# A change to a kernel

A Trainium2 kernel in raw Bass for eight cores. Each change is traced through the code before it is run; then its result is given, and at the end why.

## The inputs

From the reference program:

~~~python
kernel_name = 'mk_prb_d1_jaxref_1024_0112c8'
def setup_inputs(seed: int = 0):
    np.random.seed(seed)
    _w = jnp.asarray
    def _L0_attn_setup():
        import jax, jax.numpy as jnp
        import numpy as np
        B, T = (4, 2048)
        D_MODEL = 1024
        N_HEADS = 8
        HEAD_DIM = 256
        KV_LRANK = 64
        def _orthogonalize_per_head(w):
            chunks = w.reshape(N_HEADS, HEAD_DIM, D_MODEL)
            def ns(m):
                A = m @ m.T
                Bm = 1.5 * jnp.eye(HEAD_DIM, dtype=m.dtype) - 0.5 * A
                return Bm @ m
            return jax.vmap(ns)(chunks).reshape(w.shape)
        key = jax.random.key(seed)
        ks = jax.random.split(key, 6)
        def lin(k, out_dim, in_dim):
            bound = 1.0 / np.sqrt(in_dim)
            return jax.random.uniform(k, (out_dim, in_dim), jnp.float32, -bound, bound)
        Wq = _orthogonalize_per_head(lin(ks[0], N_HEADS * HEAD_DIM, D_MODEL))
        return {'x': jax.random.normal(ks[1], (B, T, D_MODEL), jnp.float32), 'Wq': Wq, 'Wkv_down': lin(ks[2], KV_LRANK, D_MODEL), 'Wk_up': lin(ks[3], N_HEADS * HEAD_DIM, KV_LRANK), 'Wv_up': lin(ks[4], N_HEADS * HEAD_DIM, KV_LRANK), 'Wo': lin(ks[5], D_MODEL, N_HEADS * HEAD_DIM)}
    _L0_attn_in = _L0_attn_setup()
    def _L0_ffn_setup():
        import jax, jax.numpy as jnp
        import numpy as np
        BLOCK = 16
        _GRID = jnp.array([0.0, 0.5, 1.0, 1.5, 2.0, 3.0, 4.0, 6.0], dtype=jnp.float32)
        _MID = jnp.array([0.25, 0.75, 1.25, 1.75, 2.5, 3.5, 5.0], dtype=jnp.float32)
        def fp4_quant_dequant(x):
            shape = x.shape
            xb = x.reshape(shape[:-1] + (shape[-1] // BLOCK, BLOCK))
            scale = jnp.max(jnp.abs(xb), axis=-1, keepdims=True) / 6.0
            scale = jnp.maximum(scale, jnp.float32(1e-12))
            xn = xb / scale
            idx = jnp.searchsorted(_MID, jnp.abs(xn))
            q = _GRID[idx] * jnp.sign(xn) * scale
            return q.reshape(shape)
        def fp4_linear(x, w):
            xq = fp4_quant_dequant(x)
            wq = fp4_quant_dequant(w)
            return jnp.einsum('bsk,nk->bsn', xq, wq)
        key = jax.random.key(seed)
        k1, k2, k3, k4 = jax.random.split(key, 4)
        H, I = (1024, 2816)
        x = jax.random.normal(k1, (4, 4096, H), dtype=jnp.float32)
        w_gate = jax.random.normal(k2, (I, H), dtype=jnp.float32) * 0.02
        w_up = jax.random.normal(k3, (I, H), dtype=jnp.float32) * 0.02
        w_down = jax.random.normal(k4, (H, I), dtype=jnp.float32) * 0.02
        return {'x': x, 'w_gate': w_gate, 'w_up': w_up, 'w_down': w_down}
    _L0_ffn_in = _L0_ffn_setup()
    _d = {
        "L0_attn_x": _L0_attn_in["x"],
        "L0_attn_Wq": _L0_attn_in["Wq"],
        "L0_attn_Wkv_down": _L0_attn_in["Wkv_down"],
        "L0_attn_Wk_up": _L0_attn_in["Wk_up"],
        "L0_attn_Wv_up": _L0_attn_in["Wv_up"],
        "L0_attn_Wo": _L0_attn_in["Wo"],
        "L0_ffn_w_gate": _L0_ffn_in["w_gate"],
        "L0_ffn_w_up": _L0_ffn_in["w_up"],
        "L0_ffn_w_down": _L0_ffn_in["w_down"],
    }
    _x0 = _d["L0_attn_x"]
    _d["L0_attn_x"] = jax.random.normal(jax.random.fold_in(jax.random.key(seed), 1), (4, 4096, 1024), dtype=_x0.dtype)
    del _x0
    return _d
~~~

## The kernel

This version passes the check below. Parts that the changes do not touch are left out, as marked.

~~~python
import numpy as np
import contextlib
import concourse.bass as bass
import concourse.mybir as mybir
from concourse.bass_utils import run_bass_kernel_spmd
F32 = mybir.dt.float32
BF16 = mybir.dt.bfloat16
AF = mybir.ActivationFunctionType
ALU = mybir.AluOpType
AX = mybir.AxisListType
D = 1024
TC = 2048
# ... lines 13 to 15 left out
LR = 64
IF = 2816
KC = D // 128
SCALE = 1.0 / 16.0
BOUND2 = (SCALE * 1.02) ** 2
GRID = 2.0 ** 19
SIX = 6.0 * GRID
KADD = 12.5 * 2.0 ** 38
# ... lines 24 to 46 stand in the diff
    if _i >= 1 and _i + 1 < 16:
        UNITS.append(("x", ORD[_i + 1], 0, D))
    UNITS += [("h", _i, c0, cl) for c0, cl in HGR]
NU = len(UNITS)
UNIT_OF = {u[:3]: k for k, u in enumerate(UNITS)}
EVENTS = [(it, c) for it in range(16) for c in range(32)]
NE = len(EVENTS)
def mains_before(job):
    return sum({"K": 1, "Q": 1, "W": 2}.get(b[0], 0) for b in JOBS[:JOBS.index(job)])
def norms_before(job):
    return sum(1 for b in JOBS[:JOBS.index(job)] if b[0] in "KQ")
# ... lines 58 to 67 stand in the diff
    return k == NU - 1 or (UNITS[k][:1] == ("h",) and UNITS[k][2] == HGR[2][0] and UNITS[k + 1][0] == "h")
class Count:
    def __init__(self):
        self.n = 0
# ... lines 72 to 74 left out
def build_program():
    nc = bass.Bass("TRN2", target_bir_lowering=False, dynamic_dma_scratch_size=8192)
    x_tok = nc.dram_tensor("x_tok", [16, 128, 2, D], F32, kind="ExternalInput").ap()
    Wq = nc.dram_tensor("Wq", [8, 128, 2, D], F32, kind="ExternalInput").ap()
    WkvT2 = nc.dram_tensor("WkvT2", [128, KC * 2 * LR], F32, kind="ExternalInput").ap()
    Wku = nc.dram_tensor("Wku", [128, 16 * LR], F32, kind="ExternalInput").ap()
    Wvu = nc.dram_tensor("Wvu", [128, 16 * LR], F32, kind="ExternalInput").ap()
    WoT = nc.dram_tensor("WoT", [4, 128, 4, D], F32, kind="ExternalInput").ap()
    Wg = nc.dram_tensor("Wg", [IF, D], F32, kind="ExternalInput").ap()
    Wu = nc.dram_tensor("Wu", [IF, D], F32, kind="ExternalInput").ap()
    Wd = nc.dram_tensor("Wd", [D, IF], F32, kind="ExternalInput").ap()
    constD = nc.dram_tensor("constD", [128, 168], F32, kind="ExternalInput").ap()
    o_out = nc.dram_tensor("o_out", [TC, D], F32, kind="ExternalOutput").ap()
    xq_scr = nc.dram_tensor("xq_scr", [TC, D], BF16, kind="Internal").ap()
    sums_scr = nc.dram_tensor("sums_scr", [16, 1024], F32, kind="Internal").ap()
    rcp_scr = nc.dram_tensor("rcp_scr", [16, 1024], F32, kind="Internal").ap()
    es = contextlib.ExitStack()
    def sem(name):
        return es.enter_context(nc.semaphore(name))
    def sems(name, n):
        return [sem(f"{name}{i}") for i in range(n)]
    def at(name, shape, dt, off):
        return nc.alloc_sbuf_tensor_at(name, shape, dt, offset=off)
# ... lines 98 to 102 left out
    xr = [at(f"xr{i}", [128, 2, D], F32, R0 + 65536 + 8192 * i if i < 3 else R1 + 8192 * (i - 3)) for i in range(7)]
    WdT = at("WdT", [128, 22, D], BF16, R1)
    WoB = at("WoB", [128, 16, D], BF16, R1)
    Wku_b = at("Wku_b", [128, 16 * LR], BF16, R1 + 32768)
    Wvu_b = at("Wvu_b", [128, 16, LR], BF16, R1 + 32768)
    Wab = at("Wab", [128, 4, KC, 128], BF16, R1 + 34816)
    Wkv_b = at("Wkv_b", [128, KC * 128], BF16, R1 + 43008)
    R2 = R1 + 45056
    latT2 = at("latT2", [128, TB], BF16, R2)
    latN = at("latN", [128, 32 * 128], BF16, R2 + 8192)
    hqT = [at(f"hqT{i}", [128, 22, 128], BF16, R2 + 5632 * i) for i in range(2)]
    gs = [at(f"gs{i}", [128, 512], F32, R2 + 11264 + 2048 * i) for i in range(2)]
    R3 = R2 + 16640
# ... lines 116 to 122 stand in the diff
    P = [at(f"P{i}", [128, D], BF16, R4 + 18432 + 2048 * i) for i in range(4)]
    xnb = [at(f"xnb{i}", [128, D], BF16, R4 + 18432 + 2048 * i) for i in range(4)]
    xo = [at(f"xo{i}", [128, D], F32, R4 + 18432 + 4096 * i) for i in range(2)]
    sraw = at("sraw", [128, 512], F32, R4 + 26624)
    hqo = wqo + [at("hqo2", [128, D], BF16, R4 + 28672)]
    st = [at(f"st{i}", [128, 2, 2, 6], F32, R4 + 26624 + 96 * i) for i in range(2)]
# ... lines 129 to 135 stand in the diff
    bs = at("bs", [128, 1], F32, R4 + 27360)
    diag = at("diag", [128, 8], F32, R4 + 27392)
    rbc = at("rbc", [128, 512], F32, R4 + 28672)
    sq = [at(f"sq{i}", [128, 512], BF16, R4 + 28672 + 1024 * i) for i in range(2)]
    xqT = [at(f"xqT{i}", [128, KC, 128], BF16, R4 + (30720, 26624)[i]) for i in range(2)]
    const = at("const", [128, 168], F32, R4 + 30720)
    ident = at("ident", [128, 128], BF16, R4 + 31392)
    sel = at("sel", [128, 32], BF16, R4 + 31648)
# ... lines 144 to 150 stand in the diff
    bm2 = at("bm2", [128, 64, 2], F32, R5 + 320)
    bmgs = [at(f"bmg{i}", [128, 64], F32, (R5 + 832, R5 + 1088, R5 + 1536)[i]) for i in range(3)]
    rcp = at("rcp", [128, 64], F32, R2 + 16384)
    rs = at("rs", [128, 2, 8], F32, R5 + 1344)
    rrs = at("rrs", [128, 2, 8], F32, R5 + 1408)
    ps = es.enter_context(nc.psum_tensor("ps", [128, 8, 512], F32))
    psT = ps.bitcast(BF16)
    d_const, d_wkv, d_wku, d_wvu = [sem(n) for n in ("d_const", "d_wkv", "d_wku", "d_wvu")]
    d_x = sems("d_x", 7)
    d_xl, d_sl = sem("d_xl"), sem("d_sl")
    d_latn = sems("d_latn", 8)
    s_cast, s_wcast, s_qmax, s_kmax = [sem(n) for n in ("cast", "wcast", "qmax", "kmax")]
    d_woj = sems("d_woj", 4)
    d_win = sems("d_win", 3)
# ... lines 165 to 172 left out
    s_main, s_mainev, s_wab, s_wabev, s_sq, s_nrm = [
        sem(n) for n in ("main", "mainev", "wab", "wabev", "sq", "nrm")]
    s_b2, s_bs, s_diag, s_bb, s_negb = [sem(n) for n in ("b2", "bs", "diag", "bb", "negb")]
    s_sco, s_exp, s_av, s_sev, s_rec, s_ctx, s_vo, s_voev = [
        sem(n) for n in ("sco", "exp", "av", "sev", "rec", "ctx", "vo", "voev")]
    s_dv, s_w, s_mp, s_ma, s_q, s_f, s_xn = [sem(n) for n in ("dv", "w", "mp", "ma", "q", "f", "xn")]
    s_gu, s_sil, s_h, s_dn, s_out = [sem(n) for n in ("gu", "sil", "h", "dn", "out")]
    def tokens(t):
        return x_tok[t // 2, :, t % 2, :]
    def pair_landed(p):
        m = LOAD_OF[("x", p)]
        return d_x[m % 7], 16 * (m // 7 + 1)
    def unit_rows(k):
        kind, i, c0, cl = UNITS[k]
        if kind == "x":
            return tokens(i)
        return {"g": Wg, "u": Wu, "d": Wd}[kind][i * 128:(i + 1) * 128, c0:c0 + cl]
    def out_of(k):
        if k < KF:
            return wqo[k % 2], d_qo[k % 2], 16 * (k // 2)
        return hqo[(k - KF) % 3], d_ho[(k - KF) % 3], 16 * ((k - KF) // 3)
# ... lines 194 to 196 left out
    with nc.Block() as blk:
        @blk.sync
        def _(e):
            def load_part(m):
                kind, i = LOADS[m]
                if m >= 7:
                    before, b = LOADS[m - 7]
                    if before == "w":
# ... lines 205 to 212 stand in the diff
                    e.dma_start(out=xr[m % 7][:, :, :], in_=x_tok[i]).then_inc(d_x[m % 7], 16)
                else:
                    e.dma_start(out=xr[m % 7][:, 0, :], in_=tokens(30)).then_inc(d_x[m % 7], 16)
                    e.dma_start(out=xr[m % 7][:, 1, :], in_=tokens(31)).then_inc(d_xl, 16)
            def load(k):
                if k > 2:
                    e.wait_ge(s_q, k - 2)
                e.dma_start(out=win[k % 3][:, 0:UNITS[k][3]], in_=unit_rows(k)).then_inc(d_win[k % 3], 16)
            def put(k):
                kind, i, c0, cl = UNITS[k]
                e.wait_ge(s_f, k + 1)
                buf, done, _ = out_of(k)
                if kind == "x":
                    e.dma_start(out=xq_scr[i * 128:(i + 1) * 128, :], in_=buf[:, :]).then_inc(done, 16)
                    return
                if kind == "g":
                    dst = WgT[:, :, i * 128:(i + 1) * 128]
                elif kind == "u":
                    dst = WuT[:, :, i * 128:(i + 1) * 128]
                elif kind == "d":
                    dst = WdT[:, c0 // 128:(c0 + cl) // 128, i * 128:(i + 1) * 128]
                else:
                    dst = hqT[i % 2][:, c0 // 128:(c0 + cl) // 128, :]
                e.dma_start(out=dst, in_=buf[:, 0:cl], transpose=True).then_inc(done, 16)
            def lat_transpose(c):
                e.wait_ge(s_mainev, mains_before(f"K{KLAST[c]}") + 1)
                e.dma_start(out=latN[:, c * 512:(c + 1) * 512].rearrange("p (k m) -> p k m", m=128)[:, :, 64:128],
                            in_=latT2[0:64, c * 512:(c + 1) * 512], transpose=True).then_inc(d_latn[c], 16)
            def load_xqT(i):
                t = ORD[i]
                _, done, before = out_of(UNIT_OF[("x", t, 0)])
                e.wait_ge(done, before + 16)
                e.dma_start(out=xqT[i % 2][:, :, :], in_=xq_scr[t * 128:(t + 1) * 128, :], transpose=True).then_inc(d_xqT[i % 2], 16)
            e.dma_start(out=const[:], in_=constD).then_inc(d_const, 16)
            for m in range(len(LOADS)):
                load_part(m)
# ... lines 249 to 273 stand in the diff
                put(k)
            e.wait_ge(d_sum, 32 * 16)
            load_xqT(1)
            e.wait_ge(s_av, 512)
            for k in range(KF, NU):
                kind, i, c0, _ = UNITS[k]
                if kind == "h" and c0 == 0 and i >= 2:
                    e.wait_ge(s_dn, i - 1)
# ... lines 282 to 290 stand in the diff
        @blk.gpsimd
        def _(e):
            e.memset(powr[:, 0:2], -0.5).then_inc(s_prep, 1)
            e.memset(powr[:, 2:4], 0.5).then_inc(s_prep, 1)
# ... lines 295 to 298 left out
            def rescale(k):
                F = UNITS[k][3]
# ... lines 301 to 305 left out
                e.tensor_tensor(out=dst[:, 0:F].rearrange("p (b w) -> p b w", w=16),
                                in0=Mb[k % 2][:, 0:F].rearrange("p (b w) -> p b w", w=16),
                                in1=bmg(k)[:, 0:NB].unsqueeze(2).broadcast_to([128, NB, 16]),
                                op=ALU.mult).then_inc(s_f, 1)
            def normal(k, src):
                c = UNITS[k][1]
                e.tensor_scalar(out=win[k % 3][:, :], in0=src, scalar1=nmr[:, c:c + 1], scalar2=rstd[:, c:c + 1],
                                op0=ALU.add, op1=ALU.mult).then_inc(s_xn, 1)
            e.wait_ge(s_prep, 6)
            def inverse_deviation(n, c0, cl):
                c = slice(c0, c0 + cl)
                e.wait_ge(s_mv, n + 1)
                e.tensor_scalar(out=sd[:, c], in0=mv[:, c, 1], scalar1=1e-5, scalar2=1.0, op0=ALU.add,
                                op1=ALU.mult).then_inc(s_sd, 1)
                e.tensor_scalar(out=nmr[:, c], in0=mv[:, c, 0], scalar1=-1.0, scalar2=1.0, op0=ALU.mult,
                                op1=ALU.mult).then_inc(s_nm, 1)
                e.wait_ge(s_sd, n + 1)
                e.tensor_tensor(out=rstd[:, c], in0=sd[:, c], in1=powr[:, 0:cl], op=ALU.pow).then_inc(s_rs, 1)
                e.wait_ge(s_nm, n + 1)
                e.wait_ge(s_rs, n + 1)
            def apply(t):
                if t >= 4:
                    e.wait_ge(s_tr, t - 3)
# ... lines 329 to 351 stand in the diff
            e.wait_ge(s_b2, 1)
            e.tensor_tensor(out=bs[:, :], in0=b2[:, :], in1=powr[:, 2:3], op=ALU.pow).then_inc(s_bs, 1)
            e.wait_ge(s_main, N_MAIN)
# ... lines 355 to 373 left out
                    e.wait_ge(s_ctx, it)
                e.dma_start(out=rbc[0:64, :], in_=rcp_scr[it:it + 1, 0:512].broadcast_to([64, 512])).then_inc(d_rbc, 16)
                e.dma_start(out=rbc[64:128, :], in_=rcp_scr[it:it + 1, 512:1024].broadcast_to([64, 512])).then_inc(d_rbc, 16)
# ... lines 377 to 383 stand in the diff
                for step, k in enumerate(att_units(it)):
                    if it >= 1 and step == 0:
# ... lines 386 to 391 stand in the diff
                    if it >= 1 and step == 1:
                        inverse_spread(it - 1)
            sums_out(15)
# ... lines 395 to 398 left out
            def load_xo(i):
                if i >= 2:
                    e.wait_ge(d_st[i % 2], 16 * (i // 2))
                e.dma_start(out=xo[i % 2][:, :], in_=tokens(ORD[i])).then_inc(d_xo[i % 2], 16)
            def store(i):
                t = ORD[i]
# ... lines 405 to 408 left out
            for k in (KF - 2, KF - 1):
                e.wait_ge(out_of(k)[1], out_of(k)[2] + 16)
            for k in range(KF, NU):
                kind, i, c0, _ = UNITS[k]
                if k == KF + 2:
                    e.wait_ge(s_ctx, 16)
                if not at_once(k):
                    e.wait_ge(s_w, k + 2)
                rescale(k)
                if kind == "h" and c0 == 0 and i >= 2:
                    store(i - 2)
                if kind == "h" and c0 == HGR[1][0] and i >= 2:
                    load_xo(i)
                if kind == "h" and c0 == 0 and k + 3 < NU and UNITS[k + 3][0] == "x":
                    e.wait_ge(d_win[k % 3], 16 * (loads_before(k + 3) + 1))
                    normal(k + 3, win[k % 3][:, :])
            store(14)
            e.wait_ge(s_out, 16)
            e.dma_start(out=o_out[ORD[15] * 128:(ORD[15] + 1) * 128, 0:512], in_=xo[1][:, 0:512]).then_inc(d_st[1], 16)
# ... lines 428 to 430 left out
        def _(e):
# ... lines 432 to 440 left out
            def norm(job):
                r = norms_before(job)
                e.wait_ge(s_sq, r + 1)
                if job[0] == "K":
                    ci = int(job[1:])
                    if 2 <= ci < 8:
                        e.wait_ge(s_kmax, ci - 1)
                    c0, cl = KCH[ci]
                    s0 = c0 % 512
                    e.matmul(ps[:, KBANK[ci], s0:s0 + cl], selk[:, :], sq[r % 2][:, 0:cl],
                             start=True, stop=True).then_inc(s_nrm, 1)
                else:
                    j, g = int(job[1]), QGROUP_OF[job]
                    if g >= 2:
                        e.wait_ge(s_qmax, g - 1)
                    e.matmul(ps[32 * j:32 * j + 32, 4 + g % 2, :], sel[:, :], sq[r % 2][:, :],
                             start=True, stop=True).then_inc(s_nrm, 1)
            def main(job, w, c0, cl):
                n = mains_before(job)
                if n >= 2:
                    e.wait_ge(s_mainev, n - 1)
                for kc in range(KC):
                    mm = e.matmul(ps[:, n % 2, 0:cl], w(kc), xnT[:, kc, c0:c0 + cl],
                                  start=(kc == 0), stop=(kc == KC - 1))
# ... lines 465 to 470 stand in the diff
                        e.wait_ge(s_mainev, n + half - 1)
                    for kc in range(4 * half, 4 * half + 4):
                        for a in range(2):
                            m0 = (kc % 4) * 128 + a * 64
# ... lines 475 to 495 stand in the diff
                    wab(job)
                if job[0] == "Q":
                    j, qc = int(job[1]), int(job[2])
                    e.wait_ge(s_mainev, mains_before(f"W{j}") + 2)
                    e.wait_ge(s_trev, 4 * qc + 4)
                    main(job, lambda kc: Wab[:, j, kc, :], 512 * qc, 512)
# ... lines 502 to 505 left out
            def scores(ev):
                it, c = EVENTS[ev]
                qc, j = it // 4, it % 4
                for a in range(2):
                    r = slice(64 * a, 64 * a + 64)
                    mm = e.matmul(ps[:, 2 * (ev % 2) + a, :], latT2[r, c * 128:(c + 1) * 128],
                                  qT[r, j, qc * 512:(qc + 1) * 512], start=True, stop=True)
                mm.then_inc(s_sco, 1)
            def wvo(it, n, m):
                j, b = VO_AT[it], 4 + 2 * ((it + 1) % 2)
                if n == 0 and m == 0:
                    e.wait_ge(d_wvu, 16)
                    e.wait_ge(d_woj[j], 16)
                    e.wait_ge(s_ctx, it)
                for h in range(2):
                    hc = (2 * j + h) * 2 + m
                    mm = e.matmul(ps[h * 64:(h + 1) * 64, b + n, :], Wvu_b[:, hc, :],
                                  WoB[:, hc, n * 512:(n + 1) * 512], start=(m == 0), stop=(m == 1))
                if n == 1 and m == 1:
                    mm.then_inc(s_vo, 1)
            def context(ev):
# ... lines 527 to 529 left out
                if c == 0 and it - 1 in VO_AT:
                    e.wait_ge(s_voev, VO_AT[it - 1] + 1)
# ... lines 532 to 534 left out
                for n, w0 in enumerate((c * 128 + 64, c * 128)):
                    for a in range(2):
                        mm = e.matmul(ps[64 * a:64 * a + 64, b + n, :], latN[:, w0:w0 + 64],
# ... lines 538 to 543 left out
            e.matmul(ps[:, 6, 0:8], ones[:, :], diag[:, :], start=True, stop=True).then_inc(s_bb, 1)
            for ev in range(2, NE + 2):
                e.wait_ge(s_exp, ev - 1)
                if ev < NE:
# ... lines 548 to 555 stand in the diff
                    cg = 6 * t + ci
                    if cg == 2:
                        e.wait_ge(s_ctx, 15)
# ... lines 559 to 561 left out
                    for kc in range(KC):
                        e.matmul(ps[:, b, 0:cl], xqT[t % 2][:, kc, :], WgT[:, kc, c0:c0 + cl],
                                 start=(kc == 0), stop=(kc == KC - 1))
                    for kc in range(KC):
                        mm = e.matmul(ps[:, b + 1, 0:cl], xqT[t % 2][:, kc, :], WuT[:, kc, c0:c0 + cl],
                                      start=(kc == 0), stop=(kc == KC - 1))
                    mm.then_inc(s_gu, 1)
            def down(i):
                t = ORD[i]
# ... lines 571 to 574 left out
                for j in range(4):
                    for n in range(2):
                        e.matmul(ps[:, 6 + n, :], qT[:, j, t * 128:(t + 1) * 128],
                                 Wvo[:, j, n * 512:(n + 1) * 512], start=(j == 0), stop=False)
                for c in range(22):
                    if c in (0, 8, 16):
                        _, done, before = out_of(UNIT_OF[("h", i, c * 128)])
                        e.wait_ge(done, before + 16)
                    for n in range(2):
                        mm = e.matmul(ps[:, 6 + n, :], hqT[i % 2][:, c, :],
                                      WdT[:, c, n * 512:(n + 1) * 512], start=False, stop=(c == 21))
                mm.then_inc(s_dn, 1)
            def last_down():
                t = ORD[15]
                e.wait_ge(s_h, 94)
                for j in range(4):
                    for n in range(2):
                        e.matmul(ps[:, n, :], qT[:, j, t * 128:(t + 1) * 128],
# ... lines 593 to 602 left out
                for n in range(2):
                    for c in range(16, 22):
                        mm = e.matmul(ps[:, n, :], hqT[1][:, c, :], WdT[:, c, n * 512:(n + 1) * 512],
# ... lines 606 to 609 left out
            for t in range(16):
                gate_up(t)
                if t == 1:
                    for k in (KF - 2, KF - 1):
# ... lines 614 to 618 left out
        def _(e):
            e.preload_act_table(AF.Exp)
            def evict_t(p):
                for t in (2 * p, 2 * p + 1):
                    e.wait_ge(s_tr, t + 1)
                    e.activation(out=xnT[:, :, t * 128:(t + 1) * 128],
                                 in_=psT[:, 2 + t % 2, :].rearrange("p (c n) -> p c n", c=KC),
                                 func=AF.Identity).then_inc(s_trev, 1)
            def evict_main(job, dst, cl):
                n, r = mains_before(job), norms_before(job)
                src = ps[:, n % 2, 0:cl]
                e.wait_ge(s_main, n + 1)
# ... lines 631 to 633 left out
                e.activation(out=dst, in_=src, func=AF.Identity).then_inc(s_mainev, 1)
            def evict_wab(job):
                n, j = mains_before(job), int(job[1])
                for half in range(2):
# ... lines 638 to 668 stand in the diff
                    j, qc = int(job[1]), int(job[2])
                    evict_main(job, qT[:, j, qc * 512:(qc + 1) * 512], 512)
            e.wait_ge(s_negb, 1)
            for ev in range(NE):
                src = ps[:, 2 * (ev % 2):2 * (ev % 2) + 2, :]
# ... lines 674 to 682 left out
            def silu(i, g):
                for ci in (2 * g, 2 * g + 1):
                    cg, cl = 6 * i + ci, HCH[ci][1]
                    e.wait_ge(s_gu, cg + 1)
                    if cg >= 2:
                        e.wait_ge(s_h, cg - 1)
                    e.activation(out=gs[cg % 2][:, 0:cl], in_=ps[:, 2 * (cg % 3), 0:cl], func=AF.Silu).then_inc(s_sil, 1)
            for i in range(16):
                k1 = UNIT_OF[("h", i, 0)]
                if UNITS[k1 - 1][0] == "x":
# ... lines 693 to 700 left out
        def _(v):
            dv = Count()
            def blocks(k):
                F = UNITS[k][3]
                return win[k % 3][:, 0:F].rearrange("p (b w) -> p b w", w=16)
            def block_max(k):
                NB = UNITS[k][3] // 16
                v.tensor_reduce(out=bm2[:, 0:NB, 0], in_=blocks(k), axis=AX.X, op=ALU.max,
                                apply_absolute_value=True).then_inc(s_dv, 1)
                if k >= 3:
                    v.wait_ge(s_f, k - 2)
                v.wait_ge(s_dv, dv.up())
                v.tensor_reduce(out=bmg(k)[:, 0:NB], in_=bm2[:, 0:NB, :], axis=AX.X, op=ALU.max).then_inc(s_dv, 1)
                v.wait_ge(s_dv, dv.up())
                v.reciprocal(rcp[:, 0:NB], bmg(k)[:, 0:NB]).then_inc(s_dv, 1)
                return dv.up()
            def to_unit(k, ready):
                NB = UNITS[k][3] // 16
                v.wait_ge(s_dv, ready)
                v.scalar_tensor_tensor(out=blocks(k), in0=blocks(k), scalar=-SHRINK * SIX,
                                       in1=rcp[:, 0:NB].unsqueeze(2).broadcast_to([128, NB, 16]),
# ... lines 722 to 731 stand in the diff
            def to_grid_down(k, up):
                F = UNITS[k][3]
                v.wait_ge(s_dv, up)
                v.scalar_tensor_tensor(out=Mb[k % 2][:, 0:F], in0=Mb[k % 2][:, 0:F], scalar=KADD,
                                       in1=win[k % 3][:, 0:F], op0=ALU.add, op1=ALU.subtract).then_inc(s_q, 1)
            def to_grid(k):
                to_grid_down(k, to_grid_up(k))
            def from_grid(k):
                F = UNITS[k][3]
                NB = F // 16
                dst, done, before = out_of(k)
                v.wait_ge(s_q, k + 1)
                if before:
                    v.wait_ge(done, before)
                v.scalar_tensor_tensor(out=dst[:, 0:F].rearrange("p (b w) -> p b w", w=16),
                                       in0=Mb[k % 2][:, 0:F].rearrange("p (b w) -> p b w", w=16),
                                       scalar=1.0 if UNITS[k][0] == "x" else 1.0 / (SIX * SIX),
                                       in1=bmg(k)[:, 0:NB].unsqueeze(2).broadcast_to([128, NB, 16]),
                                       op0=ALU.mult, op1=ALU.mult).then_inc(s_f, 1)
            def key_norms(c):
                v.wait_ge(s_nrm, norms_of(f"K{KLAST[c]}"))
                v.tensor_reduce(out=km[:, c:c + 1], in_=ps[:, 6 + c % 2, :], axis=AX.X, op=ALU.max).then_inc(s_kmax, 1)
            def query_norms(g):
                v.wait_ge(s_nrm, norms_of(QGROUPS[g][-1]))
                v.tensor_reduce(out=qm[:, g:g + 1], in_=ps[:, 4 + g % 2, :], axis=AX.X, op=ALU.max).then_inc(s_qmax, 1)
            def statistics(n, p, tiles):
                for a in tiles:
                    for hf in range(2):
                        v.bn_stats(out=st[n % 2][:, a, hf, :],
                                   in_=xr[LOAD_OF[("x", p)] % 7][:, a, hf * 512:(hf + 1) * 512]).then_inc(s_dv, 1)
# ... lines 762 to 767 left out
            def pair(p):
                v.wait_ge(*pair_landed(p))
                v.wait_ge(s_dv, dv.n)
# ... lines 771 to 786 stand in the diff
            v.tensor_copy(out=sel[:, :], in_=const[:, 136:168]).then_inc(s_con, 1)
            v.memset(ps[:, 4, :], 0.0).then_inc(s_con, 1)
# ... lines 789 to 821 stand in the diff
            statistics(15, 15, (0,))
# ... lines 823 to 836 stand in the diff
            v.wait_ge(s_dv, dv.up())
            v.tensor_scalar(out=b2[:, :], in0=qmx[:, :], scalar1=kmx[:, 0:1], scalar2=BOUND2,
                            op0=ALU.mult, op1=ALU.mult).then_inc(s_b2, 1)
            v.wait_ge(s_bs, 1)
            v.tensor_scalar(out=diag[:, :], in0=const[:, 0:8], scalar1=bs[:, 0:1], scalar2=-1.0,
                            op0=ALU.mult, op1=ALU.mult).then_inc(s_diag, 1)
            v.wait_ge(s_bb, 1)
            v.tensor_reduce(out=negB[:, :], in_=ps[:, 6, 0:8].rearrange("p (j a) -> p j a", a=2), axis=AX.X,
                            op=ALU.min).then_inc(s_negb, 1)
            def sums_evict(it):
# ... lines 847 to 849 left out
                v.tensor_copy(out=sraw[:, :], in_=ps[:, 5 + 2 * (it % 2), :]).then_inc(s_sev, 1)
# ... lines 851 to 853 left out
            def context_evict(it):
                qc, j = it // 4, it % 4
                v.wait_ge(d_rbc, 32 * (it + 1))
                v.tensor_tensor(out=qT[:, j, qc * 512:(qc + 1) * 512], in0=ps[:, 4 + 2 * (it % 2), :], in1=rbc[:, :],
                                op=ALU.mult).then_inc(s_ctx, 1)
            def wvo_evict(j):
                v.wait_ge(s_vo, j + 1)
                v.tensor_copy(out=Wvo[:, j, :].rearrange("p (c n) -> p c n", c=2),
# ... lines 862 to 884 stand in the diff
            from_grid(KF - 1)
            sums_evict(15)
            def add(i):
                v.wait_ge(s_dn, i + 1)
                v.wait_ge(d_xo[i % 2], 16 * (i // 2 + 1))
                v.tensor_tensor(out=xo[i % 2][:, :].rearrange("p (c n) -> p c n", c=2),
                                in0=xo[i % 2][:, :].rearrange("p (c n) -> p c n", c=2), in1=ps[:, 6:8, :],
                                op=ALU.add).then_inc(s_out, 1)
            for k in range(KF, NU):
                kind, i, g0, _ = UNITS[k]
                if kind == "x":
                    v.wait_ge(s_xn, tokens_upto(k))
                else:
                    for ci in (g0 // 512, g0 // 512 + 1):
                        cg = 6 * i + ci
                        c0, cl = HCH[ci]
                        v.wait_ge(s_sil, cg + 1)
                        v.tensor_tensor(out=win[k % 3][:, c0 - g0:c0 - g0 + cl], in0=gs[cg % 2][:, 0:cl],
                                        in1=ps[:, 2 * (cg % 3) + 1, 0:cl], op=ALU.mult).then_inc(s_h, 1)
                    v.wait_ge(s_h, 6 * i + g0 // 512 + 2)
                inverted = block_max(k)
                if k > KF and not at_once(k - 1):
                    to_grid(k - 1)
                to_unit(k, inverted)
                if k == KF:
                    recip(15)
                if k == KF + 1:
                    context_evict(15)
                if kind == "h" and g0 == 0 and i >= 2:
                    add(i - 2)
                if at_once(k):
                    to_grid(k)
            add(14)
            v.wait_ge(d_xo[1], 16 * 8)
            for n in range(2):
                v.wait_ge(s_dn, 16 + n)
                v.tensor_tensor(out=xo[1][:, n * 512:(n + 1) * 512], in0=xo[1][:, n * 512:(n + 1) * 512],
                                in1=ps[:, n, :], op=ALU.add).then_inc(s_out, 1)
# ... lines 923 to 965 left out
~~~

## The check

Each version is built for the chip and then run in the instruction-level simulator with its race detector on. The run must end, and the outputs must be finite and agree with the reference within bounds. A version can fail by a data race, a semaphore race, a deadlock, NaN or inf, wrong values, a read of memory that it has not written, or a refusal by the build. The simulator fills memory that was never written with NaN and refuses most reads of bytes that still belong to an earlier tile.

## Change 1, to the kernel above

~~~diff
--- before.py
+++ after.py
@@ -24,23 +24,23 @@
 SHRINK = 1.0 - 2.0 ** -22
 HCH = [(0, 512), (512, 512), (1024, 512), (1536, 512), (2048, 512), (2560, 256)]
 HGR = [(0, 1024), (1024, 1024), (2048, 768)]
-ORD = [0, 2, 1, 3, 4, 5, 6, 7, 8, 9, 10, 11, 12, 13, 14, 15]
-VO_AT = {3: 0, 4: 1, 5: 2, 6: 3}
+ORD = [0, 1, 2, 3, 4, 5, 6, 7, 8, 9, 10, 11, 12, 13, 14, 15]
+VO_AT = {4: 0, 5: 1, 6: 2, 7: 3}
 LOADS = [("x", 0), ("x", 1), ("w", 0), ("w", 1), ("x", 2), ("x", 3), ("w", 2), ("w", 3), ("x", 4), ("x", 5),
          ("w", 4), ("w", 5), ("x", 6), ("x", 7), ("w", 6), ("w", 7)] + [("x", p) for p in range(8, 16)]
 LOAD_OF = {v: m for m, v in enumerate(LOADS)}
-JOBS = """T0 T1 K0 C0 C1 W0 Q00 T2 T3 K1 Q01 C2 C3 W1 Q10 Q11 T4 T5 K2 W2 Q02 Q20 Q12 Q21 T6 Q22 T7 W3 K3 Q03
-          T8 Q30 Q13 T9 Q31 Q23 T10 K4 Q32 T11 Q33 T12 K5 T13 T14 K6 K7 T15 K8""".split()
+JOBS = """T0 T1 K0 W0 Q00 T2 T3 K1 Q01 W1 Q10 Q11 T4 T5 K2 Q02 Q12 W2 Q20 Q21 T6 Q22 T7 K3 Q03 T8 Q13 W3
+          Q30 T9 Q31 Q23 T10 K4 Q32 T11 Q33 T12 K5 T13 T14 K6 K7 T15 K8""".split()
 KCH = [(512 * c, 512) for c in range(7)] + [(3584, 256), (3840, 256)]
 KBANK = [6, 7, 6, 7, 6, 7, 6, 7, 7]
 KLAST = [0, 1, 2, 3, 4, 5, 6, 8]
-QGROUPS = [["Q00"], ["Q01", "Q10"], ["Q11", "Q02", "Q20"], ["Q12", "Q21"], ["Q22", "Q03", "Q30"],
-           ["Q13", "Q31", "Q23"], ["Q32"], ["Q33"]]
+QGROUPS = [["Q00"], ["Q01", "Q10"], ["Q11", "Q02"], ["Q12", "Q20"], ["Q21"], ["Q22", "Q03", "Q13", "Q30"],
+           ["Q31", "Q23"], ["Q32"], ["Q33"]]
 QGROUP_OF = {q: g for g, qs in enumerate(QGROUPS) for q in qs}
-UNITS = [("x", t, 0, D) for t in ORD[:2]]
-KA = len(UNITS)
-UNITS += [("g", i, 0, D) for i in range(22)] + [("u", i, 0, D) for i in range(22)]
+UNITS = [("g", i, 0, D) for i in range(22)] + [("u", i, 0, D) for i in range(22)]
 K_GU = len(UNITS)
+UNITS += [("x", t, 0, D) for t in ORD[:2]]
+K_D = len(UNITS)
 UNITS += [("d", i, c0, cl) for i in range(8) for c0, cl in HGR]
 KF = len(UNITS)
 for _i in range(16):
@@ -58,10 +58,9 @@
 def norms_of(job):
     return norms_before(job) + 1
 def att_units(it):
-    n = KF - KA
-    return range(KA + n * it // 16, KA + n * (it + 1) // 16)
+    return range(KF * it // 16, KF * (it + 1) // 16)
 def loads_before(k):
-    return sum(1 for m in range(k % 3, k, 3) if m >= KA and UNITS[m][0] != "h")
+    return sum(1 for m in range(k % 3, k, 3) if UNITS[m][0] != "h")
 def tokens_upto(k):
     return sum(1 for m in range(k + 1) if UNITS[m][0] == "x")
 def at_once(k):
@@ -116,7 +115,7 @@
     qT = at("qT", [128, 4, TC], BF16, R3)
     Wvo = at("Wvo", [128, 4, D], BF16, R3 + 16384)
     R4 = R3 + 26624
-    Wq_b = at("Wq_b", [128, 4, D], BF16, R3 + 16384)
+    Wq_b = [at("Wq_b0", [128, 4, D], BF16, R3 + 16384), at("Wq_b1", [128, 4, D], BF16, R3 + 59392 + 1472)]
     win = [at(f"win{i}", [128, D], F32, R4 + 4096 * i) for i in range(3)]
     Mb = [at("Mb0", [128, D], BF16, R4 + 12288), at("Mb1", [128, D], BF16, R3 + 24576)]
     wqo = [at(f"wqo{i}", [128, D], BF16, R4 + 14336 + 2048 * i) for i in range(2)]
@@ -129,7 +128,7 @@
     mv = at("mv", [128, 32, 2], F32, R4 + 26816)
     sd = at("sd", [128, 32], F32, R4 + 27072)
     km = at("km", [128, 8], F32, R4 + 27200)
-    qm = at("qm", [128, 8], F32, R4 + 27232)
+    qm = at("qm", [128, 9], F32, R4 + 27424)
     kmx = at("kmx", [128, 1], F32, R4 + 27264)
     qmx = at("qmx", [128, 1], F32, R4 + 27296)
     b2 = at("b2", [128, 1], F32, R4 + 27328)
@@ -144,7 +143,7 @@
     selk = at("selk", [128, 128], BF16, R4 + 31712)
     ones = at("ones", [128, 128], F32, R4 + 31968)
     R5 = R4 + 32768
-    powr = at("powr", [128, 4], F32, R5 + 1504)
+    powr = at("powr", [128, 4], F32, R5)
     negB = at("negB", [128, 4], F32, R5 + 32)
     rstd = at("rstd", [128, 32], F32, R5 + 64)
     nmr = at("nmr", [128, 32], F32, R5 + 192)
@@ -205,8 +204,6 @@
                         e.wait_ge(s_cast, b + 1)
                     else:
                         e.wait_ge(s_apply, 2 * b + 2)
-                        if b < KA:
-                            e.wait_ge(s_xn, b + 1)
                 if kind == "w":
                     e.dma_start(out=xr[m % 7][:, :, :], in_=Wq[i]).then_inc(d_x[m % 7], 16)
                 elif i < 15:
@@ -249,25 +246,21 @@
                 if m == 1:
                     e.dma_start(out=win[1][:, :], in_=WkvT2).then_inc(d_wkv, 16)
                     e.dma_start(out=win[2][:, :], in_=Wku).then_inc(d_wku, 16)
-                if m == 13:
-                    put(0)
-                if m == 15:
-                    put(1)
+                if m == 18:
                     lat_transpose(0)
-                if m == 18:
+                if m == 19:
                     lat_transpose(1)
-                if m == 21:
-                    lat_transpose(2)
             e.wait_ge(s_wcast, 2)
-            for k in range(KA, KA + 3):
+            for k in range(3):
                 load(k)
-            for c in range(3, 8):
+            for c in range(2, 8):
                 lat_transpose(c)
-            for k in range(KA, KF):
-                if k == KA:
+            for k in range(KF):
+                if k == 0:
                     e.wait_ge(s_main, N_MAIN)
-                if k == UNIT_OF[("d", 0, 0)]:
+                if k == K_D:
                     e.wait_ge(s_vo, 4)
+                if k == K_D + 2:
                     load_xqT(0)
                 if k + 3 < KF:
                     load(k + 3)
@@ -282,9 +275,9 @@
                 if kind == "h" and c0 == 0 and k + 3 < NU and UNITS[k + 3][0] == "x":
                     load(k + 3)
                 put(k)
-                if kind == "h" and c0 == 0 and 1 <= i < 15:
-                    e.wait_ge(s_gu, 6 * i)
-                    load_xqT(i + 1)
+                if kind == "x":
+                    e.wait_ge(s_gu, 6 * (ORD.index(i) - 1))
+                    load_xqT(ORD.index(i))
             e.wait_ge(s_out, 17)
             e.dma_start(out=o_out[ORD[15] * 128:(ORD[15] + 1) * 128, 512:1024], in_=xo[1][:, 512:1024]).then_inc(d_sl, 16)
             e.wait_ge(d_sl, 16)
@@ -329,23 +322,10 @@
                 e.tensor_scalar(out=xnb[t % 4][:, :], in0=xr[LOAD_OF[("x", t // 2)] % 7][:, t % 2, :],
                                 scalar1=nmr[:, t:t + 1], scalar2=rstd[:, t:t + 1], op0=ALU.add,
                                 op1=ALU.mult).then_inc(s_apply, 1)
-            def cast(h):
-                m = LOAD_OF[("w", h)]
-                e.wait_ge(d_x[m % 7], 16 * (m // 7 + 1))
-                e.wait_ge(s_main, mains_before(f"W{h // 2 - 1}") + 2)
-                e.tensor_scalar(out=Wq_b[:, 2 * (h % 2):2 * (h % 2) + 2, :], in0=xr[m % 7][:, :, :], scalar1=1.0,
-                                scalar2=1.0, op0=ALU.mult, op1=ALU.mult).then_inc(s_cast, 1)
             for p in range(15):
                 inverse_deviation(p, 2 * p, 2)
                 apply(2 * p)
                 apply(2 * p + 1)
-                if p < KA:
-                    if p == 1:
-                        e.wait_ge(s_wcast, 1)
-                    normal(p, xr[LOAD_OF[("x", p)] % 7][:, 0, :])
-                if p in (5, 7):
-                    cast(p - 1)
-                    cast(p)
             for t in (30, 31):
                 inverse_deviation(t - 15, t, 1)
                 apply(t)
@@ -377,7 +357,8 @@
             def square(k):
                 cl = UNITS[k][3]
                 e.wait_ge(s_w, k + 1)
-                e.wait_ge(s_f, k - 1)
+                if k >= 2:
+                    e.wait_ge(s_f, k - 1)
                 e.tensor_tensor(out=Mb[k % 2][:, 0:cl], in0=win[k % 3][:, 0:cl], in1=win[k % 3][:, 0:cl],
                                 op=ALU.mult).then_inc(s_mp, 1)
             for it in range(16):
@@ -386,6 +367,9 @@
                         sums_out(it - 1)
                     if it >= 1 and step == 1:
                         inverse_out(it - 1)
+                    if UNITS[k][0] == "x":
+                        e.wait_ge(d_win[k % 3], 16 * (loads_before(k) + 1))
+                        normal(k, win[k % 3][:, :])
                     square(k)
                     if it >= 1 and step == 0:
                         sums_spread(it - 1)
@@ -465,6 +449,8 @@
                 mm.then_inc(s_main, 1)
             def wab(job):
                 n, j = mains_before(job), int(job[1])
+                if j == 0:
+                    e.wait_ge(s_wcast, 2)
                 e.wait_ge(s_cast, 2 * j + 2)
                 for half in range(2):
                     if n + half >= 2:
@@ -475,21 +461,20 @@
                             for c in range(2):
                                 hc = 4 * j + 2 * a + c
                                 mm = e.matmul(ps[:, (n + half) % 2, m0:m0 + 64],
-                                              Wq_b[:, 2 * a + c, kc * 128:(kc + 1) * 128], Wku_b[:, hc * 64:hc * 64 + 64],
+                                              Wq_b[j % 2][:, 2 * a + c, kc * 128:(kc + 1) * 128], Wku_b[:, hc * 64:hc * 64 + 64],
                                               start=(c == 0), stop=(c == 1))
                     mm.then_inc(s_main, 1)
             e.wait_ge(s_prep, 6)
             e.wait_ge(s_con, 4)
-            e.wait_ge(s_wcast, 2)
             last = None
             for job in JOBS:
-                if job[0] == "C":
-                    continue
                 if job[0] == "T":
                     transposes(int(job[1:]))
                 if job[0] == "K":
                     ci = int(job[1:])
                     c0, cl = KCH[ci]
+                    if ci == 0:
+                        e.wait_ge(s_wcast, 1)
                     e.wait_ge(s_trev, (c0 + cl) // 128)
                     main(job, lambda kc: Wkv_b[:, kc * 128:(kc + 1) * 128], c0, cl)
                 if job[0] == "W":
@@ -548,8 +533,8 @@
                     scores(ev)
                 context(ev - 2)
                 it, c = EVENTS[ev - 2]
-                if it in VO_AT and 21 <= c < 25:
-                    wvo(it, (c - 21) // 2, (c - 21) % 2)
+                if it in VO_AT and 27 <= c < 31:
+                    wvo(it, (c - 27) // 2, (c - 27) % 2)
             def gate_up(t):
                 e.wait_ge(d_xqT[t % 2], 16 * (t // 2 + 1))
                 for ci, (c0, cl) in enumerate(HCH):
@@ -638,31 +623,23 @@
                     e.wait_ge(s_main, n + half + 1)
                     e.activation(out=Wab[:, j, 4 * half:4 * half + 4, :].rearrange("p k m -> p (k m)"),
                                  in_=ps[:, (n + half) % 2, :], func=AF.Identity).then_inc(s_mainev, 1)
-            def cast(h):
-                m = LOAD_OF[("w", h)]
-                e.wait_ge(d_x[m % 7], 16 * (m // 7 + 1))
-                if h >= 2:
-                    e.wait_ge(s_main, mains_before(f"W{h // 2 - 1}") + 2)
-                e.activation(out=Wq_b[:, 2 * (h % 2):2 * (h % 2) + 2, :], in_=xr[m % 7][:, :, :],
-                             func=AF.Identity).then_inc(s_cast, 1)
             def square(k):
                 cl = UNITS[k][3]
                 e.wait_ge(s_w, k + 1)
                 if k >= 2:
                     e.wait_ge(s_f, k - 1)
                 e.activation(out=Mb[k % 2][:, 0:cl], in_=win[k % 3][:, 0:cl], func=AF.Square).then_inc(s_ma, 1)
-            e.wait_ge(d_wkv, 16)
-            e.activation(out=Wkv_b[:, :], in_=win[1][:, :], func=AF.Identity).then_inc(s_wcast, 1)
-            e.wait_ge(d_wku, 16)
-            e.activation(out=Wku_b[:, :], in_=win[2][:, :], func=AF.Identity).then_inc(s_wcast, 1)
             for job in JOBS:
                 if job[0] == "T":
                     evict_t(int(job[1:]))
+                if job == "T1":
+                    e.wait_ge(d_wkv, 16)
+                    e.activation(out=Wkv_b[:, :], in_=win[1][:, :], func=AF.Identity).then_inc(s_wcast, 1)
+                    e.wait_ge(d_wku, 16)
+                    e.activation(out=Wku_b[:, :], in_=win[2][:, :], func=AF.Identity).then_inc(s_wcast, 1)
                 if job[0] == "K":
                     c0, cl = KCH[int(job[1:])]
                     evict_main(job, latT2[:, c0:c0 + cl], cl)
-                if job[0] == "C":
-                    cast(int(job[1:]))
                 if job[0] == "W":
                     evict_wab(job)
                 if job[0] == "Q":
@@ -722,10 +699,10 @@
                                        op0=ALU.mult, op1=ALU.mult).then_inc(s_w, 1)
             def to_grid_up(k):
                 F = UNITS[k][3]
-                if KA <= k < KF:
-                    v.wait_ge(s_mp, k - KA + 1)
+                if k < KF:
+                    v.wait_ge(s_mp, k + 1)
                 else:
-                    v.wait_ge(s_ma, k + 1 if k < KA else KA + k - KF + 1)
+                    v.wait_ge(s_ma, k - KF + 1)
                 v.scalar_tensor_tensor(out=win[k % 3][:, 0:F], in0=Mb[k % 2][:, 0:F], scalar=KADD,
                                        in1=win[k % 3][:, 0:F], op0=ALU.add, op1=ALU.add).then_inc(s_dv, 1)
                 return dv.up()
@@ -771,16 +748,13 @@
                 if p >= 2:
                     v.wait_ge(s_mv, p - 1)
                 statistics(p, p, (0, 1))
-            def token_unit(k):
-                v.wait_ge(s_xn, k + 1)
-                to_unit(k, block_max(k))
-                if k >= 2:
-                    v.wait_ge(s_f, k - 1)
-                v.wait_ge(s_w, k + 1)
-                v.tensor_tensor(out=Mb[k % 2][:, :], in0=win[k % 3][:, :], in1=win[k % 3][:, :],
-                                op=ALU.mult).then_inc(s_ma, 1)
-                to_grid(k)
-                from_grid(k)
+            def cast(j):
+                for h in (2 * j, 2 * j + 1):
+                    m = LOAD_OF[("w", h)]
+                    v.wait_ge(d_x[m % 7], 16 * (m // 7 + 1))
+                    if j >= 2:
+                        v.wait_ge(s_main, mains_before(f"W{j - 2}") + 2)
+                    v.tensor_copy(out=Wq_b[j % 2][:, 2 * (h % 2):2 * (h % 2) + 2, :], in_=xr[m % 7][:, :, :]).then_inc(s_cast, 1)
             v.wait_ge(s_prep, 6)
             v.wait_ge(d_const, 16)
             v.tensor_copy(out=ident[:, :], in_=const[:, 8:136]).then_inc(s_con, 1)
@@ -789,33 +763,35 @@
             v.memset(ps[:, 5, :], 0.0).then_inc(s_con, 1)
             pair(0)
             pair(1)
-            token_unit(0)
+            cast(0)
             pair(2)
             pair(3)
             key_norms(0)
-            token_unit(1)
+            cast(1)
+            pair(4)
             query_norms(0)
-            pair(4)
             pair(5)
             key_norms(1)
+            cast(2)
             pair(6)
             query_norms(1)
             pair(7)
+            query_norms(2)
+            cast(3)
+            pair(8)
             key_norms(2)
-            pair(8)
-            query_norms(2)
             pair(9)
             query_norms(3)
             pair(10)
+            query_norms(4)
+            pair(11)
             key_norms(3)
-            pair(11)
-            query_norms(4)
             pair(12)
             query_norms(5)
             pair(13)
+            query_norms(6)
+            pair(14)
             key_norms(4)
-            pair(14)
-            query_norms(6)
             v.wait_ge(*pair_landed(15))
             v.wait_ge(s_dv, dv.n)
             v.wait_ge(s_mv, 14)
@@ -823,14 +799,15 @@
             v.wait_ge(d_xl, 16)
             v.wait_ge(s_mv, 15)
             statistics(16, 15, (1,))
+            query_norms(7)
             key_norms(5)
-            query_norms(7)
+            query_norms(8)
             key_norms(6)
-            v.wait_ge(d_win[KA % 3], 16 * (loads_before(KA) + 1))
-            to_unit(KA, block_max(KA))
+            v.wait_ge(d_win[0], 16)
+            to_unit(0, block_max(0))
             key_norms(7)
             v.wait_ge(s_kmax, 8)
-            v.wait_ge(s_qmax, 8)
+            v.wait_ge(s_qmax, len(QGROUPS))
             v.tensor_reduce(out=kmx[:, :], in_=km[:, :], axis=AX.X, op=ALU.max).then_inc(s_dv, 1)
             dv.up()
             v.tensor_reduce(out=qmx[:, :], in_=qm[:, :], axis=AX.X, op=ALU.max).then_inc(s_dv, 1)
@@ -862,23 +839,25 @@
                               in_=ps[:, 4 + 2 * (j % 2):6 + 2 * (j % 2), :]).then_inc(s_voev, 1)
             for it in range(16):
                 for step, k in enumerate(att_units(it)):
-                    if k == KA:
+                    if it - 1 in VO_AT and step == 0:
+                        wvo_evict(VO_AT[it - 1])
+                    if k == 0:
                         continue
+                    if UNITS[k][0] == "x":
+                        v.wait_ge(s_xn, tokens_upto(k))
                     v.wait_ge(d_win[k % 3], 16 * (loads_before(k) + 1))
                     inverted = block_max(k)
                     up = to_grid_up(k - 1)
-                    if k - 2 >= KA:
+                    if k >= 2:
                         from_grid(k - 2)
                     to_grid_down(k - 1, up)
                     if it >= 1 and step == 0:
                         sums_evict(it - 1)
                     if it >= 1 and step == 1:
                         recip(it - 1)
+                    if it >= 1 and step == 3:
+                        context_evict(it - 1)
                     to_unit(k, inverted)
-                    if it >= 1 and step == 2:
-                        context_evict(it - 1)
-                    if step == 3 and it in VO_AT:
-                        wvo_evict(VO_AT[it])
             up = to_grid_up(KF - 1)
             from_grid(KF - 2)
             to_grid_down(KF - 1, up)
~~~

### Trace

1. Hunks in order.
   - ORD becomes the identity; VO_AT moves from `{3: 0, …}` to `{4: 0, 5: 1, 6: 2, 7: 3}`; JOBS loses its C entries; QGROUPS grows to nine; the two token units move from the head of UNITS to 44 and 45.
   - att_units and loads_before drop KA.
   - Wq_b becomes two buffers; qm and powr move.
   - Sync: `load_part` loses the s_xn wait, the lat_transpose points move, and load_xqT moves to the x units.
   - Gpsimd: early normal and cast go; normal enters the attention loop.
   - PE: waits on s_wcast move to K0 and W0; wab reads `Wq_b[j % 2]`; wvo runs at c 27 to 30.
   - ACT: the casts leave, and the Wkv and Wku casts follow T1.
   - DVE: token_unit is replaced by cast(j); the norm order changes; wvo_evict moves to step 0 of the next `it`, context_evict to step 3.

2. Space. `R5 = R4 + 32768`, `R4 = R3 + 26624`, so Wq_b1 starts at R5 + 1472 and ends at R5 + 9664. rrs ends at R5 + 1408 + 64 = R5 + 1472, so they only touch. bmgs[2] at R5 + 1536 lies inside Wq_b1, but its attention use follows `e.wait_ge(s_main, N_MAIN)` through s_bs, s_diag and s_bb, after the last wab read. If R0 is 0 and R1 is R0 + 90112, R5 is 211200 and the end is 220864. 224 KiB less the 8192 bytes of requested scratch is 221184. R0 and R1 are left out, so this fits only under that assumption. qm spans R4 + 27424 to 27460, and diag ends at 27424. powr takes R5 to R5 + 16, below negB at R5 + 32.

3. Do the loads still turn over? m=9 (x5) reuses w0's slot and needs s_cast 1; m=10 needs 2; m=13 needs 3; m=14 needs 4; m=17 needs 5; m=18 needs 6; m=21 and m=22 need 7 and 8. DVE runs cast(0) after pair(1), cast(1) after key_norms(0), cast(2) after key_norms(1), cast(3) after query_norms(2). cast(0) needs only m=2 and m=3. pair(5) needs m=9, hence s_cast 1, already given. pair(10) is m=18 and needs s_cast 6, given by cast(2). The old `s_xn` wait guarded normal's read of xr, and that read is gone too. No cycle appears here.

4. Can the new JOBS order block against the norm order? K2 asks s_kmax 1, from key_norms(0). Group 2 (Q11, Q02) asks s_qmax 1, given by query_norms(0) before pair(5). W2 follows Q12 and needs s_cast 6; cast(2) waits on s_main for W0, reached long before. Group 3 asks s_qmax 2; group 5 asks 4, from query_norms(3) after pair(9), and T8 needs only pair 8. Group 8 asks 7, from query_norms(6) before pair(14). Each wait looks backward. The placement of norm relative to the next main is in left-out lines, but either placement leaves room. `v.wait_ge(s_qmax, len(QGROUPS))` waits for nine. No group names one j twice, so no 32-partition band is overwritten before it is read.

5. First reads. K0 waits s_wcast 1 and W0 waits 2; ACT issues both casts after T1's evictions, before K0's. cast(2) rewrites Wq_b[0] after `s_main` counts W0. win[1] and win[2] are reloaded after `e.wait_ge(s_wcast, 2)`. All closed.

6. The attention units. KF = 44 + 2 + 24 = 70. att_units gives 0–3 for it=0, 17–20 for it=4, 21–25 for it=5, 43–47 for it=10, 65–69 for it=15. Every `it` has at least four steps, so `step == 3` is always met. Unit 44: gpsimd waits d_win, normalises win[2] in place and increments s_xn to 1; DVE waits `tokens_upto(44)` = 1. Its earlier square(43) precedes on gpsimd, so to_grid_up(43) is supplied.

7. The VO_AT shift. Which banks does wvo write? `j, b = VO_AT[it], 4 + 2 * ((it + 1) % 2)`. For it=4, j=0: b = 4 + 2·1 = 6, so banks 6 and 7. For it=5, j=1: b = 4. it=6, j=2: b = 6. it=7, j=3: b = 4.
   Which banks does wvo_evict read? `in_=ps[:, 4 + 2 * (j % 2):6 + 2 * (j % 2), :]`. j=0: banks 4 and 5. j=1: 6 and 7. The old map had it=3 with j=0, so b = 4 and the two agreed. Moving every `it` by one flipped the parity on the write side only; neither line is changed in the diff. The eviction now reads the other pair each time.

8. What do banks 4 and 5 hold for j=0? context_evict reads bank `4 + 2 * (it % 2)` and sums_evict bank `5 + 2 * (it % 2)`, so the context group of it=4 accumulates in 4 and 5. Wvo would receive attention context and exponent sums, finite but wrong. The product in 6 and 7 is overwritten by the context of it=5, which waits only `s_voev` ≥ 1.

9. Is that read ordered with the PE? The last wvo matmul, at c=30, increments s_vo. The PE then issues the next context, c=31 of it=4, writing banks 4 and 5. DVE enters it=5, step 0, with `wvo_evict(VO_AT[it - 1])`, which has only `v.wait_ge(s_vo, j + 1)`. Its previous work was context_evict(3) and units 17 to 20. sums_evict(4) comes later in the same step, so no wait before the copy covers the end of it=4's context. Nor does c=31 wait for s_voev: that wait stands at `c == 0` of it=5. So the PE write of c=31 and the DVE read of the same banks have no order either way. The Trainium skill's PSUM page names a TensorE write and a VectorE read in one bank and quadrant as a collision. j=1, 2 and 3 repeat it.

10. Remaining places. PE at it=5, c=0 waits s_voev 1, which DVE gives without needing it=5's context, so there is no deadlock. In the tail, the x unit of tile i waits s_gu 6·(i−1), covering tile i−2, the last reader of `xqT[i % 2]`; its own put precedes load_xqT. For i=2 that is 6, met by gate_up(0). load_xqT(0) at unit 48 follows put(44) and put(45).

11. Weighing. The prologue holds up. The fault is the bank parity of wvo_evict: an unordered PSUM read against the context matmul of c=31, met at the turn from it=4 to it=5. The wrong Wvo values would show only when outputs are compared, after the race detector has seen the conflict. A data race is forecast, with wrong values behind it.

Verdict before the run: it fails with a data race (chance of passing: 4 in 100).

### Result

The version failed with a data race.

~~~text
PsumBankConflict: PSUM bank conflict (core 0): DVE READ(ps) and the earlier PE WRITE(ps) both use PSUM bank 4, partitions 0-31, and nothing orders them: the earlier instruction is PE instruction #1579 and engine DVE is only synchronized with PE instructions through #1576.
Prior Instruction I-3545 :  PE Matmult out=[dt.float32@ps_set+2048:[[4096, 64], [1, 512]]] in=[dt.bfloat16@P3_79_set:[[1024, 128], [1, 512]], dt.bfloat16@latN_60_set+4032:[[4096, 128], [1, 64]]] start_tensor_calc=False stop_tensor_calc=True tile_size=(128, 64) tile_position=(0, 0) 
Current Instruction I-11376 : DVE TensorCopy out=[dt.bfloat16@Wvo_66_set:[[4096, 128], [1, 1024]]] in=[dt.float32@ps_set+2048:[[4096, 128], [1, 1024]]]  update:S[voev]++1
~~~

## Trying a fix

Steps 7 and 9 found it: the message's bank 4 is `wvo_evict(0)` against context c=31, PE #1579, with DVE synchronized through #1576. The eviction must follow `wvo`'s parity. Separately, `normal(44)` goes before `inverse_out(9)`, which likely waits for `recip(9)` behind DVE's s_xn wait.

~~~diff
--- before.py
+++ after.py
@@ -364,11 +364,11 @@
             for it in range(16):
                 for step, k in enumerate(att_units(it)):
+                    if UNITS[k][0] == "x":
+                        e.wait_ge(d_win[k % 3], 16 * (loads_before(k) + 1))
+                        normal(k, win[k % 3][:, :])
                     if it >= 1 and step == 0:
                         sums_out(it - 1)
                     if it >= 1 and step == 1:
                         inverse_out(it - 1)
-                    if UNITS[k][0] == "x":
-                        e.wait_ge(d_win[k % 3], 16 * (loads_before(k) + 1))
-                        normal(k, win[k % 3][:, :])
                     square(k)
                     if it >= 1 and step == 0:
@@ -837,5 +837,5 @@
                 v.wait_ge(s_vo, j + 1)
                 v.tensor_copy(out=Wvo[:, j, :].rearrange("p (c n) -> p c n", c=2),
-                              in_=ps[:, 4 + 2 * (j % 2):6 + 2 * (j % 2), :]).then_inc(s_voev, 1)
+                              in_=ps[:, 4 + 2 * ((j + 1) % 2):6 + 2 * ((j + 1) % 2), :]).then_inc(s_voev, 1)
             for it in range(16):
                 for step, k in enumerate(att_units(it)):
~~~

For j = 0 to 3 the eviction now reads banks 6, 4, 6, 4 and their neighbours, exactly where `wvo` writes; s_vo orders it, and s_voev holds back the next context. At it=10, step 1, unit 44 is normalised once its load has landed, so s_xn no longer depends on `recip(9)`. Counts and space stay unchanged. The left-out waits, and code after it=5 that the failed run never reached, remain the risk. Chance of passing: 84 in 100.

The patched version passed the check.

The run confirms the two hunks together; the patched version was not run on a chip. The bank hunk cures the fault: the copy now reads the pair that `wvo` wrote, with the change's schedule kept. Choosing b from j in `wvo` would instead put the product on the live context. The `normal` hunk rests on a guess at the left-out waits of `inverse_out`, and no run tested it alone. It holds `inverse_out(9)` back until unit 44's load has landed.

## Why change 1 failed

A wait orders a PSUM read only after the writes that it counts and whatever comes before them. `wvo_evict(0)` waits for the product finished at c=30, but it read the banks that the context of c=31 writes next, and the message reports that write as unordered. The Trainium skill's PSUM page adds that a TensorE write and a VectorE read in one bank and quadrant at the same time collide. Before the change, it=3 with j=0 gave writer and reader the same pair, while the context of that iteration used the other. A chip would be harmed even without overlap in time, since the wrong banks are copied (not run).

The trace in hindsight. The forecast was right, by the real cause: steps 7 and 9 hold. Step 8 is false in "waits only `s_voev` ≥ 1": every event also follows `e.wait_ge(s_exp, ev - 1)`, and further lines of `context` are left out. Step 2 is false in its chain for `bmgs[2]`: gpsimd raises `s_bs` before its `e.wait_ge(s_main, N_MAIN)`, so that wait does not reach the DVE through `s_bs`. The conclusion stands through `s_bb`, whose matmul the PE issues after all its jobs. Step 2's space total assumed R0 and R1, and step 4 left the placement of `norm` open; the build and the run's progress to this copy settle space and a prologue deadlock. Step 6 did not set unit 44's `normal` against `inverse_out(9)` in the same step; whether that order would block was not tested. The wrong Wvo values that step 8 foresaw are gone in the patched version, since the same bank expression carried both faults.

To carry over. When a change shifts the iteration at which a product is formed, recompute the PSUM banks on both sides if the writer picks them by iteration parity and the reader by another index, and check which waits cover what the reader's banks then hold.
